# A change to a kernel

A Trainium2 kernel in raw Bass for eight cores. Each change is traced through the code before it is run; then its result is given, and at the end why.

## The inputs

From the reference program:

~~~python
kernel_name = 'mk_prb_d1_jaxref_1024_3d6b6d'
def setup_inputs(seed: int = 0):
    np.random.seed(seed)
    _w = jnp.asarray
    def _L0_attn_setup():
        import jax, jax.numpy as jnp
        import numpy as np
        D_K = 128
        key = jax.random.key(seed)
        ks = jax.random.split(key, 5)
        B, T, D = (4, 2048, 1024)
        scale = 0.02
        return {'x': jax.random.normal(ks[0], (B, T, D), dtype=jnp.float32), 'Wq': jax.random.normal(ks[1], (D, D_K), dtype=jnp.float32) * scale, 'Wk': jax.random.normal(ks[2], (D, D_K), dtype=jnp.float32) * scale, 'Wv': jax.random.normal(ks[3], (D, D_K), dtype=jnp.float32) * scale, 'Wo': jax.random.normal(ks[4], (D_K, D), dtype=jnp.float32) * scale}
    _L0_attn_in = _L0_attn_setup()
    def _L0_ffn_setup():
        import jax, jax.numpy as jnp
        import numpy as np
        B, S, D_MODEL, D_FF = (4, 2048, 1024, 4096)
        def _quantum_transform(hidden, theta, w_real, w_imag):
            imag = w_imag * jnp.sin(theta + hidden * 0.1)
            quantum_phase = jnp.cos(theta) * w_real + jnp.sin(theta) * w_imag
            return hidden + quantum_phase * imag * 0.1
        key = jax.random.key(seed)
        ks = jax.random.split(key, 8)
        return {'x': jax.random.normal(ks[0], (B, S, D_MODEL), dtype=jnp.float32), 'W1': jax.random.normal(ks[1], (D_MODEL, D_FF), dtype=jnp.float32) * (1.0 / np.sqrt(D_MODEL)), 'b1': jnp.zeros((D_FF,), dtype=jnp.float32), 'quantum_phases': jax.random.normal(ks[2], (D_FF,), dtype=jnp.float32) * (2.0 * np.pi), 'quantum_weights_real': jax.random.normal(ks[3], (D_FF,), dtype=jnp.float32) * 0.1, 'quantum_weights_imag': jax.random.normal(ks[4], (D_FF,), dtype=jnp.float32) * 0.1, 'W2': jax.random.normal(ks[5], (D_FF, D_MODEL), dtype=jnp.float32) * (1.0 / np.sqrt(D_FF)), 'b2': jnp.zeros((D_MODEL,), dtype=jnp.float32)}
    _L0_ffn_in = _L0_ffn_setup()
    _d = {
        "L0_attn_x": _L0_attn_in["x"],
        "L0_attn_Wq": _L0_attn_in["Wq"],
        "L0_attn_Wk": _L0_attn_in["Wk"],
        "L0_attn_Wv": _L0_attn_in["Wv"],
        "L0_attn_Wo": _L0_attn_in["Wo"],
        "L0_ffn_W1": _L0_ffn_in["W1"],
        "L0_ffn_b1": _L0_ffn_in["b1"],
        "L0_ffn_quantum_phases": _L0_ffn_in["quantum_phases"],
        "L0_ffn_quantum_weights_real": _L0_ffn_in["quantum_weights_real"],
        "L0_ffn_quantum_weights_imag": _L0_ffn_in["quantum_weights_imag"],
        "L0_ffn_W2": _L0_ffn_in["W2"],
        "L0_ffn_b2": _L0_ffn_in["b2"],
    }
    _x0 = _d["L0_attn_x"]
    _d["L0_attn_x"] = jax.random.normal(jax.random.fold_in(jax.random.key(seed), 1), (16, 2048, 1024), dtype=_x0.dtype)
    del _x0
    return _d
~~~

## The kernel

This version passes the check below. Parts that the changes do not touch are left out, as marked.

~~~python
import math
import numpy as np
import ml_dtypes
from contextlib import ExitStack
import concourse.bass as bass
import concourse.mybir as mybir
from concourse.bass_utils import run_bass_kernel_spmd
F32 = mybir.dt.float32
BF16 = mybir.dt.bfloat16
AF = mybir.ActivationFunctionType
ALU = mybir.AluOpType
AX = mybir.AxisListType
NCORE = 8
T = 2048
D = 1024
DK = 128
DFF = 4096
NSEQ = 2
NTOK = NSEQ * T
NCD = D // 128
NCF = DFF // 128
GT = 256
NG = NTOK // GT
GPS = T // GT
QSCALE = float(DK) ** -0.5
LNEPS = 1e-5
LAG = 5
NRB = 12
XBAR = 4
WARM = 140
VMASK = 6
RELU_ACT = 16
HEAD = 4
G0 = 3
NS = NG - G0
HALF = NCF // 2
S0 = G0 * NCF
RING = 8
SRING = 7
ZRING = 20
WRING = 4
TAIL = 13
LEAD = 12.0
RATE = 3.1
NWIDE = 8
PIECES = (1,) * 20 + (2,) * 6
NPIECE = len(PIECES)
FIRST = [sum(PIECES[:p]) for p in range(NPIECE)]
PIECE_OF = [p for p in range(NPIECE) for _ in range(PIECES[p])]
MAGIC = 1.5 * 2.0 ** 23
PI_HI = 3.140625
PI_LO = math.pi - PI_HI
UNITS = [(0, c) for c in range(HEAD)]
# ... lines 54 to 58 left out
def pair_at(k, i):
    return i if k % 2 == 0 else HALF - 1 - i
UNITS += [(g, pair_at(g - G0, i) + HALF * half) for g in range(G0, NG)
          for i in range(HALF) for half in range(2)]
NU = len(UNITS)
UNIT_OF = {gc: u for u, gc in enumerate(UNITS)}
FIRST_UNIT = {g: min(UNIT_OF[g, c] for c in range(NCF)) for g in range(NG)}
LAST_UNIT = {g: max(UNIT_OF[g, c] for c in range(NCF)) for g in range(NG)}
PASSES = [(g, a, b) for a, b in ((0, 6), (6, 12), (12, 18), (18, 25), (25, 32))
          for g in range(2)]
PASSES += [(g, 0, NCF) for g in range(2, G0)]
TURNS = [(UNIT_OF[g, c], c == a, c == b - 1, b == NCF)
         for g, a, b in PASSES for c in range(a, b)]
NT = len(TURNS)
QK_AT = {20: 0, 28: 1, 37: 2}
QK_AT.update({32 * (g - 1) + 3: g for g in range(XBAR - 1, NG)})
VV_AT = {slot + 1: g for slot, g in QK_AT.items()}
LOGITS_AT, PROBS_T_AT, MOVE_AT, EXP_AT, PV_AT = {}, {}, {}, {}, {}
LOAD_AT, STATS_AT, NORM_AT, TRANS_AT, RES_LOAD_AT, B2_AT, WO_AT = {}, {}, {}, {}, {}, {}, {}
LAGS = {}
def n_keys(J):
    return (J % 16 + 1) * 128
def n_seg(J):
    return (J % 16) // 4 + 1
def seg_w(J, si):
    return min(n_keys(J) - si * 512, 512)
def usual_lag(slot):
    return 9 if slot < 62 else LAG
# ... lines 87 to 126 left out
def second_turns():
    pass_end = [n for n in range(NT) if TURNS[n][2]]
    end_of = [min(e for e in pass_end if e >= n) for n in range(NT)]
    at, nxt = {}, 0
    for slot in range(S0 + 8):
        lag = LAGS.get(slot, LAG)
        while nxt < NT and slot - nxt >= lag:
            end = end_of[nxt]
            ns = [nxt] if nxt < end - 2 else list(range(nxt, end + 1))
            if len(ns) > 1 and slot < end + min(3, lag):
                break
            assert all(TURNS[n][0] < slot for n in ns)
            at.setdefault(slot, []).append(ns)
            nxt = ns[-1] + 1
    assert nxt == NT
    return at
TURNS_AT = second_turns()
PASS_START = [sum(b - a for _, a, b in PASSES[:p]) for p in range(11)]
WO_AFTER = {PASS_START[6] + 2: 0, PASS_START[7] + 2: 1}
# ... lines 146 to 149 left out
    for slot in sorted(TURNS_AT):
# ... lines 151 to 160 left out
TURN_DONE, BANK_DONE, EVICTED = count_turns()
EVICTS = len(EVICTED)
TURN_CALL = {n: ns[-1] for slot in TURNS_AT for ns in TURNS_AT[slot] for n in ns}
PASS_OF_TURN = [p for p, (g, a, b) in enumerate(PASSES) for _ in range(a, b)]
PASS_LAST = [sum(b - a for _, a, b in PASSES[:p + 1]) - 1 for p in range(len(PASSES))]
def ring_of_acts():
    free, buf, given = [(i, None) for i in range(NRB)], {}, {}
    for slot in range(S0 + 8):
        done = {HEAD - 1: range(0, HEAD - 1)}.get(slot, range(slot - 1, slot))
        for u in done:
            if 0 <= u < S0 and slot >= HEAD - 1:
                buf[u], given[u] = free.pop(0)
        for ns in TURNS_AT.get(slot, []):
            for n in ns:
                free.append((buf[TURNS[n][0]], ns[-1]))
    return buf, given
RB_OF, RB_GIVEN = ring_of_acts()
def on_act(u):
    return u >= S0 or (4 <= u < RELU_ACT and u % 2 == 0)
ACT_RELUS = [u for u in range(NU) if on_act(u)]
DVE_RELUS = [u for u in range(NU) if not on_act(u)]
RELU_NO = {u: i + 1 for us in (ACT_RELUS, DVE_RELUS) for i, u in enumerate(us)}
def products(k):
    ends = range(TAIL, HALF)
    order = [(m, i) for i in (0, 1) for m in (1, 2, 5)] + [(m, i) for i in (0, 1) for m in (3, 4)]
    order += [(m, i) for i in range(2, TAIL) for m in (1, 2, 5, 3, 4)]
    order += [(m, i) for m in (3, 4) for i in ends]
    order += [(m, i) for m in (2, 5) for i in (*ends, "o")] + [(1, i) for i in ends]
    n = len(order)
    order += [(m, i) for i in range(12) for m in (6, 7)]
# ... lines 191 to 193 left out
    for j, (m, i) in enumerate(order):
        at = LEAD + (j / RATE if j < n else slow + (j - n) * fast)
        yield S0 + 32 * k + int(at), m, i
PRODUCTS_AT = {}
for _k in range(NS):
    for _slot, _m, _i in products(_k):
        PRODUCTS_AT.setdefault(_slot, []).append((_k, _m, _i))
CHAINS = (3, 4, 2, 5, 1, 6, 7)
CHAIN_LAST = {3: HALF - 1, 4: HALF - 1, 2: "o", 5: "o", 1: HALF - 1, 6: "o", 7: "o"}
OUT_ORDER = {3: ((0, 1, 1),), 4: ((1, 0, 1),), 2: ((1, 1, -1), (1, 0, 1)),
             5: ((0, 0, -1), (0, 1, 1)), 1: ((1, 1, 1), (0, 0, 1)),
             6: ((1, 1, 1),), 7: ((0, 0, 1),)}
NOUT = 10
OUTS = [(m, tt, h, sign) for m in CHAINS for tt, h, sign in OUT_ORDER[m]]
LAST_OUT = {(tt, h): max(j for j, o in enumerate(OUTS) if o[1:3] == (tt, h))
            for tt in range(2) for h in range(2)}
LAST_SLOT = max(PRODUCTS_AT) + 1
def count_ring():
    seen, at = [0] * WRING, {}
    for k in range(NS):
        for i in range(HALF):
            j = pair_at(k, i) % WRING
            if k == 0 or i >= WRING:
                seen[j] += 2 if j == 3 else 1
            at[HALF * k + i] = seen[j]
    return at
RING_LOADS = count_ring()
BUILD = 66
def tiles_in_memory():
    free, ln, res = [], {4: (4, None)}, {}
    for slot in range(LAST_SLOT):
        if slot in LOAD_AT:
            ln[LOAD_AT[slot]] = free.pop(0)
        if slot in NORM_AT and (slot < 60 or ln[NORM_AT[slot]][0] < 4):
            free.append((ln[NORM_AT[slot]][0], ("norm", NORM_AT[slot])))
        if slot in RES_LOAD_AT:
# ... lines 230 to 242 left out
LN_BUF, RES_BUF = tiles_in_memory()
RES_X = {t: t for t in range(4)}
RES_X.update({t: RES_BUF[t][0] for t in RES_BUF})
def numbered(keys):
    return {key: i + 1 for i, key in enumerate(keys)}
LOGITS_NO = numbered(LOGITS_AT[s] for s in sorted(LOGITS_AT))
PROBS_T_NO = numbered(key for s in sorted(PROBS_T_AT) for key in PROBS_T_AT[s])
def count_loads():
    n, ln, res = [1, 1, 1, 1, 0], {t: 1 for t in range(4)}, {}
    for slot in range(LAST_SLOT):
# ... lines 253 to 255 left out
        if slot in LOAD_AT:
# ... lines 257 to 259 left out
        if slot in RES_LOAD_AT:
# ... lines 261 to 264 left out
LN_LAND, RES_LAND = count_loads()
def count_stores():
    n, at = [0] * 5, {}
    for tile in range(2 * NG):
        n[RES_X[tile]] += 1
        at[tile] = n[RES_X[tile]]
    return at, n
STORE_NO, STORES = count_stores()
B2_NO = STORE_NO
def banks_of_attention():
    uses = [("tr", 0), ("tr", 1), ("tr", 2), ("tr", 3), ("unit", 6), ("unit", 7)]
    def attention(slot):
        if slot in QK_AT:
            uses.append(("qk", QK_AT[slot]))
        if slot in VV_AT:
            uses.append(("vv", VV_AT[slot]))
        if slot in LOGITS_AT:
            uses.append(("logits",) + LOGITS_AT[slot])
        for key in PROBS_T_AT.get(slot, []):
            uses.append(("probs_t",) + key)
        if slot in PV_AT:
            uses.append(("pv", PV_AT[slot]))
    alone = 0
    for slot in range(LAST_SLOT):
        if slot == S0:
            alone = len(uses)
        if slot < 64:
            attention(slot)
        if slot in TRANS_AT and TRANS_AT[slot] < 2 * XBAR:
# ... lines 294 to 296 left out
    bank, before, held = {}, {}, [None, None]
# ... lines 298 to 301 left out
A_BANK, A_BEFORE, A_LAST = banks_of_attention()
def build_nc():
    nc = bass.Bass("TRN2", target_bir_lowering=False)
    def dram(name, shape, dt=F32, kind="ExternalInput"):
        return nc.dram_tensor(name, shape, dt, kind=kind).ap()
# ... lines 307 to 317 left out
    with ExitStack() as ctx:
        def sbuf(name, shape, dt=F32):
            return ctx.enter_context(nc.sbuf_tensor(name, shape, dt))
        def psum(name, shape, dt=F32):
            return ctx.enter_context(nc.psum_tensor(name, shape, dt))
        def sem(name):
            return ctx.enter_context(nc.semaphore(name))
        W1_sb = sbuf("W1_sb", [128, NCD * DFF], BF16)
        W2_sb = sbuf("W2_sb", [128, NCF * D], BF16)
# ... lines 327 to 336 left out
        X = [sbuf(f"X{i}", [128, D]) for i in range(5)]
# ... lines 338 to 363 left out
        s_first = sem("s_first")
        s_second = sem("s_second")
        s_tr = sem("s_tr")
        s_qk = sem("s_qk")
# ... lines 368 to 372 left out
        s_sin = sem("s_sin")
        s_relu_act = sem("s_relu_act")
        s_relu_dve = sem("s_relu_dve")
        s_k = sem("s_k")
# ... lines 377 to 404 left out
        l_h = [sem(f"l_h{i}") for i in range(4)]
        l_o = [[sem(f"l_o{i}{h}") for h in range(2)] for i in range(5)]
        s_pairs = sem("s_pairs")
        s_zfree = sem("s_zfree")
        s_chain = sem("s_chain")
        s_sums = sem("s_sums")
        s_differ = sem("s_differ")
        s_build = sem("s_build")
        s_kept = {6: sem("s_kept6"), 7: sem("s_kept7")}
# ... lines 414 to 425 left out
        def bank_of_unit(u):
            return first_bank[u] if u < NWIDE else psW[u % 2]
        def sines_of_unit(u):
            return first_sines[u] if u < NWIDE else ss[u % 2][:]
        def unit_before(u):
            return u - NWIDE if u < NWIDE + 2 else u - 2
        def w1_block(c, k):
            p = PIECE_OF[c]
            at = FIRST[p] * D + (k * PIECES[p] + c - FIRST[p]) * 128
            return W1_sb[:, at:at + 128]
        def w2_cols(c, h):
            return W2_sb[:, c * D + h * 512:c * D + (h + 1) * 512]
        def kept(m, c):
            at = (c if m == 6 else HALF * 2 + c) * 512
            return W2_sb[:, at:at + 512]
        def acts_of(n):
            at = 8 * D + (n % RING) * 512
            return W2_sb[:, at:at + 512]
        def sums_of(n):
            at = 12 * D + (n % SRING) * 512
            return W2_sb[:, at:at + 512]
        WoS_sb = W2_sb[:, 12 * D + SRING * 512:16 * D]
        def differ_of(n):
            r = n % ZRING
            return X[3][:].bitcast(BF16)[:, r * 256:(r + 1) * 256] if r < 8 else rb[r - 8][:]
        stage = X[4][:].bitcast(BF16)
        def ring_block(c, b):
            j = c % WRING
            if j < 3:
                at = 24 * D + (j * 5 + b) * 512
            elif b < 4:
                return stage[:, b * 512:(b + 1) * 512]
            else:
                at = 24 * D + 15 * 512
            return W2_sb[:, at:at + 512]
        def pair_done(n):
            k, i = divmod(n, HALF)
            return (s_pairs, TAIL * k + i + 1) if i < TAIL else (s_chain, 7 * k + 5)
        def differ_done(n):
            k, i = divmod(n, HALF)
            return (s_zfree, 3 * k + i // 4 + 1) if i < 12 else (s_chain, 7 * k + 7)
        def acts_out(k, m):
            return s_chain, 7 * k + CHAINS.index(m) + 1
        def outs_before(k):
            return EVICTS + NOUT * k
        def xn_columns(tile):
            g, tt = divmod(tile, 2)
            return xn[g % 3][:].rearrange("p (k n) -> p k n", k=NCD)[
                :, :, tt * 128:(tt + 1) * 128]
        def normed(tile):
            return {1: pr[:, 0:D], 2: pr[:, D:2 * D],
                    3: lg[:, 1024:1536].bitcast(BF16)}.get(tile, xn_tm[:])
        def bank_emptied(key):
# ... lines 479 to 491 left out
            return s_o, key[1] + 1
        def tensor(e):
            def idle_work(n):
                for _ in range(n):
                    e.matmul(psO[3][:, 0:128], diag[:], diag[:], start=True, stop=True,
                             skip_group_check=True)
            def take_bank(*key):
                if A_BEFORE[key] is not None:
                    e.wait_ge(*bank_emptied(A_BEFORE[key]))
                return psA[A_BANK[key]]
            def transpose_tokens(tile):
                e.wait_ge(s_norm, tile + 1)
                if tile == 0:
                    e.wait_ge(l_idn, 16)
                ps = take_bank("tr", tile)[:].bitcast(BF16)
                tm = normed(tile)
                for k in range(NCD):
                    mm = e.transpose(ps[:, k * 128:(k + 1) * 128],
                                     tm[:, k * 128:(k + 1) * 128], idn_sb[:])
                mm.then_inc(s_tr, 1)
            def wait_tokens(g):
                if g == 0:
                    e.wait_ge(s_xn_act, 2)
                elif g == 1:
                    e.wait_ge(s_xn_act, 3)
                    e.wait_ge(s_xn_dve, 1)
                elif g < XBAR:
                    e.wait_ge(s_xn_dve, 2 * g - 1)
                else:
                    e.wait_ge(l_xt, 16 * (2 * (g - XBAR) + 2))
# ... lines 522 to 537 left out
            def queries_keys(g):
                wait_tokens(g)
                if g == 0:
                    e.wait_ge(l_wqkv, 16)
                ps = take_bank("qk", g)
                for col, w in ((0, Wq_sb), (GT, Wk_sb)):
                    for k in range(NCD):
                        mm = e.matmul(
                            ps[:, col:col + GT], w[:, k * DK:(k + 1) * DK],
                            xn[g % 3][:, k * GT:(k + 1) * GT], start=(k == 0),
                            stop=(k == NCD - 1), skip_group_check=True)
                mm.then_inc(s_qk, 1)
            def values(g):
                ps = take_bank("vv", g)
                for tt in range(2):
                    for k in range(NCD):
                        mm = e.matmul(
                            ps[:, tt * 128:(tt + 1) * 128],
                            xn[g % 3][:, k * GT + tt * 128:k * GT + (tt + 1) * 128],
                            Wv_sb[:, k * DK:(k + 1) * DK], start=(k == 0),
                            stop=(k == NCD - 1), skip_group_check=True)
                mm.then_inc(s_vv, 1)
# ... lines 560 to 576 left out
            def probs_t(J, si):
                w = seg_w(J, si)
                e.wait_ge(s_diag, J + 1)
                ps = take_bank("probs_t", J, si)
                for c in range(w // 128):
                    mm = e.matmul(
                        ps[:, c * 128:(c + 1) * 128],
                        pr[:, si * 512 + c * 128:si * 512 + (c + 1) * 128], diag[:],
                        start=True, stop=True, skip_group_check=True)
                mm.then_inc(s_prt, 1)
# ... lines 587 to 600 left out
            def attention(slot):
                if slot in QK_AT:
                    queries_keys(QK_AT[slot])
                if slot in VV_AT:
                    values(VV_AT[slot])
                if slot in LOGITS_AT:
                    logits(*LOGITS_AT[slot])
                for key in PROBS_T_AT.get(slot, []):
                    probs_t(*key)
                if slot in PV_AT:
                    weighted(PV_AT[slot])
            def attention_out(g):
                if g == 0:
                    e.wait_ge(l_wo, 16)
                e.wait_ge(s_o, 2 * g + 2)
                for i in range(4):
                    tt, h = divmod(i, 2)
                    mm = e.matmul(
                        psO[i][:], o_fm[g % 2][:, tt * 128:(tt + 1) * 128],
                        Wo_sb[:, h * 512:(h + 1) * 512], start=False, stop=False,
                        skip_group_check=True)
                mm.then_inc(s_wo, 1)
            def second(ns):
                us = [TURNS[n][0] for n in ns]
                begins, ends = TURNS[ns[0]][1], TURNS[ns[-1]][2]
                for u in us:
                    g, c = UNITS[u]
                    e.wait_ge(s_relu_act if on_act(u) else s_relu_dve, RELU_NO[u])
                    if g == 0 and c == FIRST[PIECE_OF[c]]:
                        e.wait_ge(l_w2[PIECE_OF[c]], 16)
                for i in range(4):
                    tt, h = divmod(i, 2)
                    if begins and ns[0] == 0:
                        e.wait_ge(s_u, 2 + i + 1)
                    elif begins:
                        e.wait_ge(s_evict, EVICTED[ns[0] - 1, i])
                    for u in us:
                        c = UNITS[u][1]
                        mm = e.matmul(
                            psO[i][:], rb[RB_OF[u]][:, tt * 128:(tt + 1) * 128],
                            W2_sb[:, c * D + h * 512:c * D + (h + 1) * 512],
                            start=begins and u == us[0], stop=ends and u == us[-1],
                            skip_group_check=True)
                    if ends or i == 3:
                        mm.then_inc(s_second, 1)
                if ns[-1] in WO_AFTER:
                    attention_out(WO_AFTER[ns[-1]])
            def product(k, m, i):
# ... lines 649 to 655 left out
                if m == 6 and i != "o":
                    e.wait_ge(s_differ, n + 1)
                if k == 0 and (m, i) == (6, 0):
                    e.wait_ge(s_kept[7], HALF)
                    e.wait_ge(s_wos, 1)
                if i == 0:
                    if m == 6:
                        e.wait_ge(s_evict, outs_before(k) + 1)
                    elif m == 7:
                        e.wait_ge(s_evict, outs_before(k) + 2)
                    elif k > 0:
                        done = {1: 8, 2: 4, 5: 6, 3: 9, 4: 10}[m]
                        e.wait_ge(s_evict, outs_before(k - 1) + done)
                    elif m == 4:
                        e.wait_ge(*bank_emptied(A_LAST))
                    else:
                        e.wait_ge(s_evict, EVICTS)
                if i == "o":
# ... lines 674 to 677 left out
                    rhs = WoS_sb if h == 2 else Wo_sb[:, h * 512:(h + 1) * 512]
                elif m >= 6:
                    lhs = differ_of(n)[:, (m - 6) * 128:(m - 5) * 128]
                    rhs = kept(m, c)
                else:
                    at = {1: 1, 2: 3, 5: 0, 3: 0, 4: 3}[m] * 128
                    lhs = (acts_of(n) if m in (3, 4) else sums_of(n))[:, at:at + 128]
                    rhs = ring_block(c, phase.index(m))
                mm = e.matmul(bank[:], lhs, rhs, start=(i == 0 and m < 6),
                              stop=(i == CHAIN_LAST[m]), skip_group_check=True)
                if i == CHAIN_LAST[m]:
                    mm.then_inc(s_chain, 1)
                elif m == 4 and i < TAIL:
                    mm.then_inc(s_pairs, 1)
                elif m == 7 and i in (3, 7, 11):
                    mm.then_inc(s_zfree, 1)
            e.wait_ge(s_ones, 1)
# ... lines 695 to 699 left out
            for slot in range(LAST_SLOT):
                if slot < NU:
                    first(slot)
                if slot == HEAD - 1:
# ... lines 704 to 713 left out
                if slot in WO_AT:
                    attention_out(WO_AT[slot])
                for ns in TURNS_AT.get(slot, []):
                    second(ns)
                for key in PRODUCTS_AT.get(slot, []):
                    product(*key)
        def vector(e):
            def statistics(tile, buf):
                i = tile % 2
                if tile < 4:
                    e.wait_ge(l_h[tile], 16)
                else:
                    e.wait_ge(l_x[buf], 16 * LN_LAND[tile])
                e.bn_stats(bn[i][:, 0:6], X[buf][:, 0:512])
                if tile < 4:
                    e.wait_ge(l_x[tile], 16)
                e.bn_stats(bn[i][:, 6:12], X[buf][:, 512:1024]).then_inc(s_stats, 1)
                e.wait_ge(s_stats, 2 * tile + 1)
                e.bn_aggr(mv[i][:], bn[i][:]).then_inc(s_stats, 1)
                e.wait_ge(s_stats, 2 * tile + 2)
                e.tensor_scalar(rs[i][:, 0:1], mv[i][:, 1:2], LNEPS, None,
                                ALU.add).then_inc(s_eps, 1)
            def normalise(tile, buf):
                i = tile % 2
                e.wait_ge(s_pow, tile + 1)
                if 4 <= tile <= 2 * XBAR:
                    e.wait_ge(s_tr, 1 if tile == 4 else tile)
                elif tile > 2 * XBAR:
                    e.wait_ge(l_xt, 16 * (tile - 2 * XBAR))
                e.tensor_scalar(normed(tile), X[buf][:], mv[i][:, 0:1], rs[i][:, 1:2],
                                ALU.subtract, ALU.mult).then_inc(s_norm, 1)
            def copy_tokens(tile):
                e.wait_ge(s_tr, tile + 1)
                if tile >= 6:
                    e.wait_ge(s_first, LAST_UNIT[tile // 2 - 3] + 1)
                src = psA[A_BANK["tr", tile]][:].bitcast(BF16).rearrange(
                    "p (k n) -> p k n", k=NCD)
                e.tensor_copy(xn_columns(tile), src).then_inc(s_xn_dve, 1)
            def relu(u):
                c = UNITS[u][1]
                e.wait_ge(s_u, u + 1)
                if RB_GIVEN[u] is not None:
                    e.wait_ge(s_second, TURN_DONE[RB_GIVEN[u]])
                e.tensor_scalar(rb[RB_OF[u]][:], u2[u % 2][:], b1c[:, c:c + 1], 0.0,
                                ALU.add, ALU.max).then_inc(s_relu_dve, 1)
            def hidden(u):
                c = UNITS[u][1]
                e.wait_ge(s_sin, u + 1)
                if u >= 2:
                    if on_act(u - 2):
                        e.wait_ge(s_relu_act, RELU_NO[u - 2])
                    elif u < RELU_ACT + 2 or u >= S0:
                        e.wait_ge(s_relu_dve, RELU_NO[u - 2])
                e.scalar_tensor_tensor(
                    u2[u % 2][:], sines_of_unit(u), Rp_sb[:, c:c + 1],
                    bank_of_unit(u)[:, 0:GT], ALU.mult, ALU.add).then_inc(s_u, 1)
            def unit(u):
                if u >= 1 and not on_act(u - 1):
                    relu(u - 1)
                hidden(u)
            def combine(n):
                u = S0 + 2 * n + 1
                acts = acts_of(n)
                ap = acts.ap
                e.wait_ge(s_relu_act, RELU_NO[u])
                if n >= SRING:
                    e.wait_ge(*pair_done(n - SRING))
                else:
                    e.wait_ge(s_kept[6], 12 + n // 2 + 1)
                row = ap[0]
                twice = bass.AP(acts.tensor, acts.offset, [list(row), [128, 2], [0, 2], [1, 128]])
                other = bass.AP(acts.tensor, acts.offset + 256,
                                [list(row), [0, 2], [128, 2], [1, 128]])
                e.tensor_tensor(sums_of(n).rearrange("p (a b c) -> p a b c", a=2, b=2), twice,
                                other, ALU.add).then_inc(s_sums, 1)
                if n == 0:
                    for h in range(2):
                        e.wait_ge(l_o[3][h], 16)
                elif n == 8:
                    e.wait_ge(s_second, TURN_DONE[NT - 1])
                elif n >= ZRING:
                    e.wait_ge(*differ_done(n - ZRING))
                ends = bass.AP(acts.tensor, acts.offset, [list(row), [384, 2], [1, 128]])
                e.tensor_tensor(differ_of(n).rearrange("p (a c) -> p a c", a=2),
                                acts[:, 128:384].rearrange("p (a c) -> p a c", a=2), ends,
                                ALU.subtract).then_inc(s_differ, 1)
            def keep(m, c):
                row = c if m == 6 else HALF + c
                if m == 6:
                    if c == 0:
                        e.wait_ge(l_plain, 16 * 8)
                    e.wait_ge(s_build, 3 * (c + 1))
                else:
                    e.wait_ge(s_build, 3 * (c // 2 + 1))
                if c > 0:
                    e.wait_ge(s_kept[m], c)
                e.wait_ge(s_second, TURN_DONE[TURN_CALL[NCF * (G0 - 1) + row]])
                e.tensor_tensor(kept(m, c), w2_cols(row, 0), w2_cols(row, 1),
                                ALU.add).then_inc(s_kept[m], 1)
            def outs(k, m):
                for j, (mm, tt, h, sign) in enumerate(OUTS):
                    if mm != m:
                        continue
                    tile = 2 * (G0 + k) + tt
                    buf = RES_X[tile]
                    before = [jj for jj in range(j) if OUTS[jj][1:3] == (tt, h)]
                    e.wait_ge(*acts_out(k, m))
                    if before:
                        e.wait_ge(s_evict, outs_before(k) + before[-1] + 1)
                    else:
                        e.wait_ge(l_b2[buf], 16 * B2_NO[tile])
                    cols = X[buf][:, h * 512:(h + 1) * 512]
                    e.tensor_tensor(cols, cols, chain_bank[m][:],
                                    ALU.add if sign > 0 else ALU.subtract).then_inc(s_evict, 1)
            def see_logits(J, si):
                w = seg_w(J, si)
                ends = si == n_seg(J) - 1
                apart = ends and J >= VMASK
                ps = psA[A_BANK["logits", J, si]]
                e.wait_ge(s_logits, LOGITS_NO[J, si])
                if si == 0 and J > 0:
                    e.wait_ge(s_exp, J)
                seen = w - 128 if apart else w
                if seen:
                    op = e.tensor_scalar(
                        lg[:, si * 512:si * 512 + seen], ps[:, 0:seen], 1.0, None,
                        ALU.mult, ALU.max, accum_out=mx[:, si:si + 1])
                top = si if seen else si - 1
                if apart:
                    top += 1
                    own = lg[:, si * 512 + seen:si * 512 + w]
                    e.tensor_tensor(own, ps[:, seen:w], mask_sb[:],
                                    ALU.add).then_inc(s_own, 1)
                    e.wait_ge(s_own, J - VMASK + 1)
                    op = e.tensor_reduce(mx[:, top:top + 1], own, AX.X, ALU.max)
                op.then_inc(s_seen, 1)
                if ends:
                    e.wait_ge(s_seen, LOGITS_NO[J, si])
                    e.tensor_reduce(mx[:, 5:6], mx[:, 0:top + 1], AX.X, ALU.max,
                                    negate=True).then_inc(s_max, 1)
            def normalise_probs(J):
                n = n_keys(J)
                e.wait_ge(s_exp, J + 1)
                e.reciprocal(sm[J % 2][:, 1:2], sm[J % 2][:, 0:1]).then_inc(s_sum, 1)
                e.wait_ge(s_sum, J + 1)
                if J >= 2 * (XBAR - 1):
                    e.tensor_scalar(pr[:, 0:n], pr[:, 0:n], sm[J % 2][:, 1:2], None,
                                    ALU.mult).then_inc(s_diag, 1)
                else:
                    if J == 0:
                        e.wait_ge(s_tr, 4)
                    else:
                        e.wait_ge(s_prt, PROBS_T_NO[J - 1, n_seg(J - 1) - 1])
                    e.tensor_scalar(diag[:], idn_sb[:], sm[J % 2][:, 1:2], None,
                                    ALU.mult).then_inc(s_diag, 1)
            def attention(slot):
                if slot == 22:
                    e.wait_ge(s_tr, 4)
                if slot in LOGITS_AT:
                    see_logits(*LOGITS_AT[slot])
                if slot in EXP_AT:
                    normalise_probs(EXP_AT[slot])
            def evict(ns):
                g = UNITS[TURNS[ns[0]][0]][0]
                for i in range(4):
                    tt, h = divmod(i, 2)
                    tile = 2 * g + tt
                    buf = RES_X[tile]
                    e.wait_ge(s_second, BANK_DONE[ns[-1], i])
                    if TURNS[ns[-1]][3]:
                        e.wait_ge(l_b2[buf], 16 * B2_NO[tile])
                    e.tensor_tensor(X[buf][:, h * 512:(h + 1) * 512], psO[i][:],
                                    X[buf][:, h * 512:(h + 1) * 512],
                                    ALU.add).then_inc(s_evict, 1)
# ... lines 888 to 891 left out
            e.wait_ge(s_angle, 1)
            e.tensor_scalar(tmp[0], tmp[0], MAGIC, None, ALU.subtract).then_inc(s_angle, 1)
            e.wait_ge(s_angle, 2)
            e.scalar_tensor_tensor(tmp[1], tmp[0], -PI_HI, thc, ALU.mult,
# ... lines 896 to 902 left out
            e.wait_ge(s_phase, 2)
            e.tensor_tensor(tmp[4], tmp[4], tmp[5], ALU.add).then_inc(s_phase, 1)
            e.wait_ge(s_phase, 3)
            e.scalar_tensor_tensor(Rp_sb[:], tmp[4], 0.1, wic, ALU.mult,
                                   ALU.mult).then_inc(s_phase, 1)
            e.scalar_tensor_tensor(ph_sb[:], b1c, 0.1, tmp[1], ALU.mult,
                                   ALU.add).then_inc(s_phase, 1)
            statistics(0, 0)
            statistics(1, 1)
            normalise(0, 0)
            normalise(1, 1)
            statistics(2, 2)
            statistics(3, 3)
            normalise(2, 2)
            normalise(3, 3)
            for slot in range(LAST_SLOT):
                if slot == HEAD - 1:
                    copy_tokens(3)
                    e.wait_ge(s_phase, 5)
                    for u in range(HEAD):
                        unit(u)
                elif HEAD <= slot < NU:
                    if slot >= S0 + 3 and (slot - S0) % 2 == 1:
                        combine((slot - S0 - 3) // 2)
                    unit(slot)
                elif slot == NU + 1:
                    combine(HALF * NS - 1)
                if slot < 64:
                    attention(slot)
                if slot in STATS_AT:
                    statistics(STATS_AT[slot], LN_BUF[STATS_AT[slot]][0])
                if slot in NORM_AT:
                    normalise(NORM_AT[slot], LN_BUF[NORM_AT[slot]][0])
                if slot in TRANS_AT and TRANS_AT[slot] < 2 * XBAR:
                    copy_tokens(TRANS_AT[slot])
                if slot >= 64:
                    attention(slot)
                for ns in TURNS_AT.get(slot, []):
                    if TURNS[ns[-1]][2]:
                        evict(ns)
                if slot == S0 + 10:
                    e.wait_ge(s_kept[6], HALF)
                    e.tensor_tensor(WoS_sb, Wo_sb[:, 0:512], Wo_sb[:, 512:D],
                                    ALU.add).then_inc(s_wos, 1)
                if slot >= BUILD + 8 and slot % 2 == 0 and (slot - BUILD - 8) // 2 < HALF:
                    keep(6, (slot - BUILD - 8) // 2)
                if 0 <= slot - (S0 - HALF + 8) < HALF:
                    keep(7, slot - (S0 - HALF + 8))
                for k, m, i in PRODUCTS_AT.get(slot, []):
                    if i == CHAIN_LAST[m]:
                        outs(k, m)
        def scalar(e):
            def copy_tokens(tile):
                e.wait_ge(s_tr, tile + 1)
                src = psA[A_BANK["tr", tile]][:].bitcast(BF16).rearrange(
                    "p (k n) -> p k n", k=NCD)
                e.copy(xn_columns(tile), src).then_inc(s_xn_act, 1)
            def sines(u):
                c = UNITS[u][1]
                e.wait_ge(s_first, u + 1)
                if u == 0:
                    e.wait_ge(s_phase, 5)
                if u >= NWIDE:
                    e.wait_ge(s_u, unit_before(u) + 1)
                e.activation(sines_of_unit(u), bank_of_unit(u)[:, 0:GT], AF.Sin, scale=0.1,
                             bias=ph_sb[:, c:c + 1]).then_inc(s_sin, 1)
            def relu(u):
                c = UNITS[u][1]
                e.wait_ge(s_u, u + 1)
                if u >= S0:
                    n, half = divmod(u - S0, 2)
                    if n < RING and half == 0:
                        e.wait_ge(s_kept[6], 8 + n // 2 + 1)
                    if n >= RING and half == 0:
                        e.wait_ge(*pair_done(n - RING))
                    acts = acts_of(n)[:, half * GT:(half + 1) * GT]
                else:
                    if RB_GIVEN[u] is not None:
                        e.wait_ge(s_second, TURN_DONE[RB_GIVEN[u]])
                    acts = rb[RB_OF[u]][:]
                e.activation(acts, u2[u % 2][:], AF.Relu,
                             bias=b1c[:, c:c + 1]).then_inc(s_relu_act, 1)
            def queries_keys(g):
                ps = psA[A_BANK["qk", g]]
                pos = (g % GPS) * GT
                e.wait_ge(s_qk, g + 1)
                e.activation(Q_fm[:], ps[:, 0:GT], AF.Copy, scale=QSCALE)
                e.copy(K_fm[:, pos:pos + GT], ps[:, GT:2 * GT]).then_inc(s_k, 1)
            def values(g):
                pos = (g % GPS) * GT
                e.wait_ge(s_vv, g + 1)
                e.copy(V_tm[:, pos:pos + GT],
                       psA[A_BANK["vv", g]][:, 0:GT]).then_inc(s_v, 1)
            def probs_t(J, si):
                w = seg_w(J, si)
                e.wait_ge(s_prt, PROBS_T_NO[J, si])
                e.copy(pT[:, si * 512:si * 512 + w],
                       psA[A_BANK["probs_t", J, si]][:, 0:w]).then_inc(s_pt, 1)
            def weighted(J):
                g, half = divmod(J, 2)
                e.wait_ge(s_pv, J + 1)
                if g >= G0 + 2:
                    e.wait_ge(*acts_out(g - 2 - G0, 7))
                elif g >= 2:
                    e.wait_ge(s_wo, g - 1)
                e.copy(o_fm[g % 2][:, half * 128:(half + 1) * 128],
                       psA[A_BANK["pv", J]][:, 0:128]).then_inc(s_o, 1)
            def exponentials(J):
                n = n_keys(J)
                e.preload_act_table_set("exp_and_others")
                e.wait_ge(s_max, J + 1)
                if J == 0:
                    e.wait_ge(s_tr, 3)
                elif J <= 2 * (XBAR - 1):
                    e.wait_ge(s_prt, PROBS_T_NO[J - 1, n_seg(J - 1) - 1])
                else:
                    e.wait_ge(l_pt, 16 * (J - 2 * (XBAR - 1)))
                e.activation(pr[:, 0:n], lg[:, 0:n], AF.Exp, bias=mx[:, 5:6],
                             accum_out=sm[J % 2][:, 0:1]).then_inc(s_exp, 1)
                e.preload_act_table_set("trig_and_small")
            def attention(slot):
                if slot in QK_AT:
                    queries_keys(QK_AT[slot])
                if slot in VV_AT:
                    values(VV_AT[slot])
                for key in PROBS_T_AT.get(slot, []):
                    probs_t(*key)
                if slot in PV_AT:
                    weighted(PV_AT[slot])
                if slot in EXP_AT:
                    exponentials(EXP_AT[slot])
            e.dma_start(idn_sb[:], idn).then_inc(l_idn, 16)
            for tile in range(4):
                e.dma_start(X[tile][:, 512:D],
                            x_in[tile * 128:(tile + 1) * 128, 512:D]).then_inc(l_x[tile], 16)
            e.preload_act_table_set("trig_and_small")
            e.wait_ge(s_angle, 4)
            e.activation(tmp[2], tmp[1], AF.Sin)
            e.activation(tmp[3], tmp[1], AF.Sin, bias=fc_sb[:, 0:1]).then_inc(s_trig, 1)
            copy_tokens(0)
            copy_tokens(1)
            for slot in range(LAST_SLOT):
                if slot < NU:
                    sines(slot)
                if slot == HEAD - 1:
                    copy_tokens(2)
                if HEAD <= slot <= NU and on_act(slot - 1):
                    relu(slot - 1)
                attention(slot)
        def gpsimd(e):
            def load_w1(*pieces):
                for p in pieces:
                    cols = NCD * PIECES[p] * 128
                    src = w1[FIRST[p] * 128 * D:FIRST[p] * 128 * D + 128 * cols].rearrange(
                        "(p c) -> p c", p=128)
                    e.dma_start(W1_sb[:, FIRST[p] * D:FIRST[p] * D + cols],
                                src).then_inc(l_w1[p], 16)
            def load_w2(*pieces):
                for p in pieces:
                    cols = PIECES[p] * D
                    src = w2[FIRST[p] * 128 * D:FIRST[p] * 128 * D + 128 * cols].rearrange(
                        "(p c) -> p c", p=128)
                    e.dma_start(W2_sb[:, FIRST[p] * D:FIRST[p] * D + cols],
                                src).then_inc(l_w2[p], 16)
            def power(tile):
                i = tile % 2
                e.wait_ge(s_eps, tile + 1)
                e.tensor_tensor(rs[i][:, 1:2], rs[i][:, 0:1], fc_sb[:, 1:2],
                                ALU.pow).then_inc(s_pow, 1)
            def add_b2(tile):
                buf = RES_X[tile]
                if tile >= 4:
                    e.wait_ge(l_x[buf], 16 * RES_LAND[tile])
                e.dma_start(X[buf][:], b2rep, accum_op=ALU.add).then_inc(l_b2[buf], 16)
            def build(c):
                lo, hi = c, HALF + c
                if c == 0:
                    e.wait_ge(s_norm, 8)
                e.wait_ge(l_w2[PIECE_OF[lo]], 16)
                e.wait_ge(l_w2[PIECE_OF[hi]], 16)
                for b, (x, y, op) in enumerate((
                        (w2_cols(lo, 0), w2_cols(hi, 1), ALU.add),
                        (w2_cols(lo, 1), w2_cols(hi, 1), ALU.subtract),
                        (w2_cols(hi, 0), w2_cols(lo, 0), ALU.subtract))):
                    n = 3 * c + b
                    if n >= 4:
                        e.wait_ge(l_stage[n % 4], 16 * (n // 4))
                    e.tensor_tensor(stage[:, n % 4 * 512:(n % 4 + 1) * 512], x, y,
                                    op).then_inc(s_build, 1)
            e.wait_ge(l_h[0], 16)
            e.wait_ge(l_x[0], 16)
            load_w1(0, 1, 2)
            e.wait_ge(l_const, 16)
            power(0)
            load_w1(3)
            power(1)
            load_w1(4, 5, 6)
            power(2)
            load_w2(0)
            power(3)
            load_w2(1)
            load_w1(7)
            load_w2(2, 3, 4, 5)
            load_w1(8, 9, 10, 11)
            e.dma_start(Wqkv_sb[:], wqkv).then_inc(l_wqkv, 16)
            load_w1(12)
            load_w2(6, 7)
            load_w1(13)
            load_w2(8, 9, 10, 11)
            load_w1(14, 15, 16, 17, 18)
            load_w2(12, 13)
            load_w1(19)
            load_w2(14, 15, 16, 17)
            load_w1(20)
            e.dma_start(Wo_sb[:], wo).then_inc(l_wo, 16)
            load_w1(21, 22)
            load_w2(18, 19, 20)
            load_w1(23)
            load_w2(21, 22)
            load_w1(24, 25)
            load_w2(23, 24, 25)
            for slot in range(LAST_SLOT):
                if slot in STATS_AT:
                    power(STATS_AT[slot])
                if slot in B2_AT:
                    add_b2(B2_AT[slot])
                if slot >= BUILD and slot < BUILD + 2 * HALF and (slot - BUILD) % 2 == 0:
                    build((slot - BUILD) // 2)
                for ns in TURNS_AT.get(slot, []):
                    if ns[-1] in B2_AFTER:
                        g = B2_AFTER[ns[-1]]
                        for tt in range(2):
                            e.wait_ge(s_evict, EVICTED[PASS_LAST[6 + g], 2 * tt + 1])
                            add_b2(2 * g + tt)
        def sync(e):
            def load_x(tile, buf):
                e.dma_start(X[buf][:],
                            x_in[tile * 128:(tile + 1) * 128, :]).then_inc(l_x[buf], 16)
            def wait_emptied(buf, by):
                kind, tile = by
                if kind == "norm":
                    e.wait_ge(s_norm, tile + 1)
                else:
                    e.wait_ge(l_o[buf][0], 16 * STORE_NO[tile])
                    e.wait_ge(l_o[buf][1], 16 * STORE_NO[tile])
            def move_tokens(tile):
                e.wait_ge(s_norm, tile + 1)
                e.wait_ge(s_first, LAST_UNIT[tile // 2 - 3] + 1)
                e.dma_start_transpose(xn_columns(tile), xn_tm[:]).then_inc(l_xt, 16)
            def move_probs(J):
                n = n_keys(J)
                dst = pT[:, 0:n].rearrange("p (c q) -> p c q", q=128)
                e.wait_ge(s_diag, J + 1)
                e.wait_ge(s_pv, J)
                e.dma_start_transpose(dst, pr[:, 0:n]).then_inc(l_pt, 16)
            def store_outs(k, m):
                for j, (mm, tt, h, _) in enumerate(OUTS):
                    if mm != m or LAST_OUT[tt, h] != j:
                        continue
                    tile = 2 * (G0 + k) + tt
                    buf = RES_X[tile]
                    e.wait_ge(s_evict, outs_before(k) + j + 1)
                    e.dma_start(out[tile * 128:(tile + 1) * 128, h * 512:(h + 1) * 512],
                                X[buf][:, h * 512:(h + 1) * 512]).then_inc(l_o[buf][h], 16)
            def store(ns):
                g = UNITS[TURNS[ns[0]][0]][0]
                for i in range(4):
                    tt, h = divmod(i, 2)
                    tile = 2 * g + tt
                    buf = RES_X[tile]
                    e.wait_ge(s_evict, EVICTED[ns[-1], i])
                    e.dma_start(out[tile * 128:(tile + 1) * 128, h * 512:(h + 1) * 512],
                                X[buf][:, h * 512:(h + 1) * 512]).then_inc(l_o[buf][h], 16)
            def keep_plain(half, c):
                row = HALF * half + c
                src = W2_sb[:, row * D:(row + 4) * D].rearrange("p (c n) -> p c n", c=4)[
                    :, :, half * 512:(half + 1) * 512]
                dst = ws[c * 128:(c + 4) * 128, (1 + half) * 512:(2 + half) * 512].rearrange(
                    "(c p) n -> p c n", p=128)
                for p in range(PIECE_OF[row], PIECE_OF[row + 3] + 1):
                    e.wait_ge(l_w2[p], 16)
                e.dma_start(dst, src).then_inc(l_plain, 16)
            def keep_built(c):
                for b, block in enumerate((0, 3, 4)):
                    n = 3 * c + b
                    e.wait_ge(s_build, n + 1)
                    e.dma_start(ws[c * 128:(c + 1) * 128, block * 512:(block + 1) * 512],
                                stage[:, n % 4 * 512:(n % 4 + 1) * 512]).then_inc(
                                    l_stage[n % 4], 16)
            def load_ring(c):
                rows = ws[c * 128:(c + 1) * 128, :]
                if c % WRING < 3:
                    at = 24 * D + c % WRING * 2560
                    e.dma_start(W2_sb[:, at:at + 2560], rows).then_inc(l_ring[c % WRING], 16)
                else:
                    e.dma_start(stage, rows[:, 0:2048]).then_inc(l_ring[3], 16)
                    e.dma_start(ring_block(c, 4), rows[:, 2048:2560]).then_inc(l_ring[3], 16)
            e.dma_start(fp_sb[:], fpar).then_inc(l_const, 16)
            for tile in range(4):
                e.dma_start(X[tile][:, 0:512],
                            x_in[tile * 128:(tile + 1) * 128, 0:512]).then_inc(l_h[tile], 16)
            e.dma_start(mask_sb[:], maskd).then_inc(l_mask, 16)
            for slot in range(LAST_SLOT):
                if slot == 16:
# ... lines 1207 to 1227 left out
                if slot > BUILD and slot <= BUILD + 2 * HALF and (slot - BUILD) % 2 == 0:
                    keep_built((slot - BUILD) // 2 - 1)
                if slot == S0 + 8:
                    e.wait_ge(s_kept[7], HALF)
                    for j in range(4):
# ... lines 1233 to 1241 left out
            for buf in range(5):
                for h in range(2):
                    e.wait_ge(l_o[buf][h], 16 * STORES[buf])
        with nc.Block() as block:
            @block.sync
            def _(e):
                sync(e)
            @block.gpsimd
            def _(e):
                gpsimd(e)
            @block.vector
            def _(e):
                vector(e)
            @block.scalar
            def _(e):
                scalar(e)
            @block.tensor
            def _(e):
                tensor(e)
    return nc
def kernel(L0_attn_x, L0_attn_Wq, L0_attn_Wk, L0_attn_Wv, L0_attn_Wo,
# ... lines 1263 to 1270 left out
    def by_piece(w, axes):
        return np.concatenate([np.ascontiguousarray(
            w(slice(128 * FIRST[p], 128 * (FIRST[p] + PIECES[p]))).transpose(axes)
        ).reshape(-1) for p in range(NPIECE)])
# ... lines 1275 to 1293 left out
    for i in range(NCORE):
# ... lines 1295 to 1298 left out
        })
    res = run_bass_kernel_spmd(nc, in_maps, core_ids=list(range(NCORE)))
    outs = [r["out"].reshape(NSEQ, T, D) for r in res.results]
    return np.ascontiguousarray(np.concatenate(outs, axis=0))
~~~

## The check

Each version is built for the chip and then run in the instruction-level simulator with its race detector on. The run must end, and the outputs must be finite and agree with the reference within bounds. A version can fail by a data race, a semaphore race, a deadlock, NaN or inf, wrong values, a read of memory that it has not written, or a refusal by the build. The simulator fills memory that was never written with NaN and refuses most reads of bytes that still belong to an earlier tile. The race detector takes semaphore waits and drains, with what follows from them, as order. Queue order serves between TensorE's matmuls and transposes, except in the row-tile case below; on another engine it does not order a compute instruction's write after an earlier compute instruction's read, whatever the distance. It also counts as data races, when nothing orders them, two engines on one PSUM bank and 32-partition quadrant, reads included; two matmuls from different row tiles of one tiling mode into one bank and quadrant; and two Pool instructions in which different Q7 cores both read or both write the same 16 partitions, the cores being counted from each operand's start partition. A wait on an engine's compute instruction covers its earlier compute instructions. Most reads of SBUF or PSUM bytes last written under another tensor's name are refused, padding included.

## Change 1, to the kernel above

~~~diff
--- before.py
+++ after.py
@@ -786,17 +786,6 @@
                                 [list(row), [0, 2], [128, 2], [1, 128]])
                 e.tensor_tensor(sums_of(n).rearrange("p (a b c) -> p a b c", a=2, b=2), twice,
                                 other, ALU.add).then_inc(s_sums, 1)
-                if n == 0:
-                    for h in range(2):
-                        e.wait_ge(l_o[3][h], 16)
-                elif n == 8:
-                    e.wait_ge(s_second, TURN_DONE[NT - 1])
-                elif n >= ZRING:
-                    e.wait_ge(*differ_done(n - ZRING))
-                ends = bass.AP(acts.tensor, acts.offset, [list(row), [384, 2], [1, 128]])
-                e.tensor_tensor(differ_of(n).rearrange("p (a c) -> p a c", a=2),
-                                acts[:, 128:384].rearrange("p (a c) -> p a c", a=2), ends,
-                                ALU.subtract).then_inc(s_differ, 1)
             def keep(m, c):
                 row = c if m == 6 else HALF + c
                 if m == 6:
@@ -975,6 +964,7 @@
                         e.wait_ge(s_kept[6], 8 + n // 2 + 1)
                     if n >= RING and half == 0:
                         e.wait_ge(*pair_done(n - RING))
+                        e.wait_ge(s_differ, n - RING + 1)
                     acts = acts_of(n)[:, half * GT:(half + 1) * GT]
                 else:
                     if RB_GIVEN[u] is not None:
@@ -1089,6 +1079,22 @@
                         e.wait_ge(l_stage[n % 4], 16 * (n // 4))
                     e.tensor_tensor(stage[:, n % 4 * 512:(n % 4 + 1) * 512], x, y,
                                     op).then_inc(s_build, 1)
+            def differ(n):
+                u = S0 + 2 * n + 1
+                acts = acts_of(n)
+                row = acts.ap[0]
+                e.wait_ge(s_relu_act, RELU_NO[u])
+                if n == 0:
+                    for h in range(2):
+                        e.wait_ge(l_o[3][h], 16)
+                elif n == 8:
+                    e.wait_ge(s_second, TURN_DONE[NT - 1])
+                elif n >= ZRING:
+                    e.wait_ge(*differ_done(n - ZRING))
+                ends = bass.AP(acts.tensor, acts.offset, [list(row), [384, 2], [1, 128]])
+                e.tensor_tensor(differ_of(n).rearrange("p (a c) -> p a c", a=2),
+                                acts[:, 128:384].rearrange("p (a c) -> p a c", a=2), ends,
+                                ALU.subtract).then_inc(s_differ, 1)
             e.wait_ge(l_h[0], 16)
             e.wait_ge(l_x[0], 16)
             load_w1(0, 1, 2)
@@ -1128,6 +1134,8 @@
                     add_b2(B2_AT[slot])
                 if slot >= BUILD and slot < BUILD + 2 * HALF and (slot - BUILD) % 2 == 0:
                     build((slot - BUILD) // 2)
+                if slot >= S0 + 3 and (slot - S0) % 2 == 1 and slot <= NU + 1:
+                    differ((slot - S0 - 3) // 2)
                 for ns in TURNS_AT.get(slot, []):
                     if ns[-1] in B2_AFTER:
                         g = B2_AFTER[ns[-1]]
~~~

### Trace

1. Hunks in order.
 - `combine` on the Vector engine loses the waits on `l_o[3]`, `s_second` and `differ_done`, and the subtract into `differ_of(n)` that increments `s_differ`.
 - ScalarE `relu` gains `e.wait_ge(s_differ, n - RING + 1)` for n >= 8, half 0.
 - `gpsimd` gains `differ(n)`: a `s_relu_act` wait, the three moved waits and the subtract.
 - The `gpsimd` slot loop calls it at odd offsets from S0+3 up to NU+1, after `add_b2` and `build`, before the B2_AFTER adds.

2. Loop bounds. S0 = 96, NS = 13, so NU = 96 + 416 = 512. `differ` starts at slot 99 with n = 0 and ends at slot 513 with n = (513-99)/2 = 207 = HALF*NS-1. `combine` runs at odd slots 99 to 511 (n = 0..206) and at NU+1 with 207. The sets match, so `s_differ` still reaches n+1 after differ n, from one engine only.

3. Operands. The subtract reads `acts_of(n)`, SBUF bf16 in W2_sb, and writes X[3] as bf16 or `rb`. No PSUM operand appears, which the PSUM page of the Trainium skill forbids to GpSimd. Columns 128:384 form [2,128]; `ends` takes columns 0 and 384; all stay within 512. Every operand starts at partition 0, so each Q7 core keeps its own 16 partitions.

4. Are the acts written first? For n = 0, u = 97; the wait is on `RELU_NO[97]`. ScalarE writes half 0 (u = 96) earlier, and a wait on an engine's compute instruction covers its earlier compute ones. Both halves are in, under W2_sb's name.

5. Can ScalarE overwrite acts that GpSimd still reads? Relu for n = 8 reuses the slot of n = 0. The old `s_u` wait no longer covers the subtract, since Vector does not do it. The new wait is `s_differ >= 1`, exactly differ 0; at n = 207 it is 200, exactly differ 199. Half 1 follows half 0 on ScalarE. The sums read on Vector stays covered: relu(u) waits `s_u` u+1, and `hidden(u)` follows that older combine. No gap there.

6. Is the destination free? For r < 8, X[3]: n = 0 waits 16 on both `l_o[3]` semaphores. Those stores waited on `s_evict`, after Vector's earlier uses of X[3], and the evict had waited for the b2 DMA. For n = 8, `s_second >= TURN_DONE[95]` closes TensorE's reads of `rb`, and TensorE had waited for the relus that wrote it. n = 1..7 and 9..19 follow on the same queue, after those waits.

7. Reuse at n = 20 is of n = 0: `s_zfree >= 1`, incremented at (7,3), after products 6 and 7 of i = 0..3. At n = 32, n-20 = 12 waits `s_chain >= 7`, all of k = 0. Consumers wait `s_differ` n+1 at m = 6, and m = 7 of that i comes later on TensorE. Part of `products` is left out, but the guards are the same expressions as before, moved with their write.

8. Did Vector need the removed waits? The `sums_of` write comes before them and has `pair_done` or `s_kept[6]`. `outs` waits `acts_out` and `s_evict` or `l_b2`; `keep` waits `TURN_DONE`; `evict` waits `BANK_DONE`. Nothing remaining on Vector touches X[3] or `rb` after those points without its own wait.

9. Can GpSimd's queue now close a cycle? Differ 0 at slot 99 needs tile 3 stored, which needs its b2 add on GpSimd. That add follows pass 7, whose turns end at 50 of 96, in an earlier slot by the printed pass order; the B2_AFTER table is left out. `build` ends at slot 96.

10. Middle trip, n = 20, slot 139: it needs relu 137, issued by ScalarE at slot 138. Relu of n = 28 needs differ 20 at slot 153, so GpSimd may lag by 14 slots. `power` at slot s waits on Vector at slot s, whose relus need differs from earlier slots only.

11. An `add_b2` may hold GpSimd on a residual load, which waits for an earlier store. That store's products 6 of group k need differ up to 16k+11, or 16k+15 if the left-out order goes so far: slots S0+32k+25 or +33. Chain 6 starts near S0+32k+38 (82 products at 3.1 a slot after 12). Those differs therefore precede any add that follows the store. B2_AT itself is left out, but an add placed after its store's slot closes no cycle.

12. Weighing: every access moved to GpSimd carries its wait. The riskiest is the relu overwrite of the acts ring, closed by `e.wait_ge(s_differ, n - RING + 1)`. The remaining doubt is a queue cycle through unseen B2_AT slots. The expected result is a pass, with the same values from the same subtraction.

Verdict before the run: it passes the check (chance of passing: 88 in 100).

### Result

The version passed the check. It also gave the right result on a Trainium2 chip.

## Why change 1 passed

A near version failed with a data race:

~~~text
RaceCondition: Single-core race (core 0)
WRITE(W2_sb) without proper synchronization with prior op READ(W2_sb) which is Pool instruction #128, but this WRITE is only synchronized with Pool instructions through #127.
Prior Instruction I-1200 :  PL TensorTensor out=[dt.bfloat16@X3_set+1024:[[2048, 128], [1, 256]]] in=[dt.bfloat16@W2_sb_set+10368:[[32768, 128], [1, 256]], dt.bfloat16@W2_sb_set+10240:[[32768, 128], [384, 2], [1, 128]]] op=AluOpType.subtract  update:S[s_differ]++1
[cut]
~~~

From that version to this one:

~~~diff
--- before.py
+++ after.py
@@ -965,4 +965,5 @@
                     if n >= RING and half == 0:
                         e.wait_ge(*pair_done(n - RING))
+                        e.wait_ge(s_differ, n - RING + 1)
                     acts = acts_of(n)[:, half * GT:(half + 1) * GT]
                 else:
~~~

The riskiest point is the acts ring. Before the change, Vector did the subtract inside `combine`. A later relu waits `s_u`, which Vector increments after that older combine, so the reuse was ordered. The change moves the read to GpSimd, and `s_u` does not count GpSimd's subtracts. `pair_done(n - RING)` does not either: it counts TensorE products m = 4, or a chain end before product 6, and in the printed lines of `product` TensorE waits `s_differ` only at m = 6.

The line `e.wait_ge(s_differ, n - RING + 1)` closes it: relu n = 8 waits 1, relu n = 207 waits 200, each count reached when differ n-8 has completed.

The near version lacks only that line. Its message names I-1200, a Pool subtract reading W2_sb+10240 = 8192 + 4·512 and writing X3+1024 = 4·256, which fits differ 4. The WRITE's instruction is cut from the message; it is likely the ScalarE relu for n = 12, half 0, whose wait would be 5. What ordered Pool through #127 is not printed.

The deciding rule is in the message: a write must be synchronised with the prior Pool read, here with Pool instructions through #128. The wait comes from the code.

The trace in hindsight. The forecast was right, and for the real cause. Step 5 decided it: it saw that `s_u` lost its cover once the subtract left Vector, and matched the new count to differ n-8, first and last trips. Step 7 leaned on `product` and `products`, both printed only in part, step 9 on the unprinted B2_AFTER table, step 11 on the unprinted B2_AT; step 6 could see only part of `tiles_in_memory`. The simulator pass settles the queue-cycle doubt of steps 9 to 11 for the simulator, and the chip run gave the right result too.

To carry over. When a read of a reused ring buffer moves to another engine, check that the buffer's next writer is ordered after that engine's read, by a wait on its completion count or by what follows from other waits; waits that covered the old reader need not carry over.
